# A change to a kernel

A Trainium2 kernel in Tile for eight cores. Each change is traced through the code before it is run; then its result is given, and at the end why.

## The inputs

From the reference program:

~~~python
kernel_name = 'mk_prb_d1_jaxref_r4_09bffb'
_drawn_inputs = setup_float32
def setup_float32(seed: int=0):
    np.random.seed(seed)
    _w = jnp.asarray
    def _L0_attn_setup():
        import jax, jax.numpy as jnp
        import numpy as np
        import math
        N_EMBD = 512
        N_HEADS = 16
        HEAD_DIM = N_EMBD // N_HEADS
        CTX = 512
        def alibi_bias(seq_len: int, n_heads: int) -> jnp.ndarray:
            i = jnp.arange(seq_len)[:, None]
            j = jnp.arange(seq_len)[None, :]
            pos = jnp.where(j <= i, (j - i).astype(jnp.float32), 0.0)
            slopes = 2.0 ** (-8.0 / jnp.arange(1, n_heads + 1, dtype=jnp.float32))
            return slopes[:, None, None] * pos[None, :, :]
        def causal_mask(seq_len: int) -> jnp.ndarray:
            i = jnp.arange(seq_len)[:, None]
            j = jnp.arange(seq_len)[None, :]
            return jnp.where(j > i, -jnp.inf, 0.0).astype(jnp.float32)
        key = jax.random.key(0)
        k_x, k_qkv, k_o = jax.random.split(key, 3)
        scale = 1.0 / math.sqrt(N_EMBD)
        x = jax.random.normal(k_x, (2, CTX, N_EMBD), dtype=jnp.float32)
        W_qkv = jax.random.normal(k_qkv, (N_EMBD, 3 * N_EMBD), dtype=jnp.float32) * scale
        W_o = jax.random.normal(k_o, (N_EMBD, N_EMBD), dtype=jnp.float32) * scale
        return {'x': x, 'W_qkv': W_qkv, 'W_o': W_o}
    _L0_attn_in = _L0_attn_setup()
    def _L0_ffn_setup():
        import jax, jax.numpy as jnp
        import numpy as np
        B, S, H, E = (4, 512, 512, 8)
        key = jax.random.key(0)
        k_x, k_wg, k_w, k_b = jax.random.split(key, 4)
        x = jax.random.normal(k_x, (B, S, H), dtype=jnp.float32)
        wg = jax.random.normal(k_wg, (H, E), dtype=jnp.float32) * (1.0 / np.sqrt(H))
        W = jax.random.normal(k_w, (E, H, H), dtype=jnp.float32) * (1.0 / np.sqrt(H))
        b = jax.random.normal(k_b, (E, H), dtype=jnp.float32) * 0.01
        return {'x': x, 'wg': wg, 'W': W, 'b': b}
    _L0_ffn_in = _L0_ffn_setup()
    _d = {'L0_attn_x': _L0_attn_in['x'], 'L0_attn_W_qkv': _L0_attn_in['W_qkv'], 'L0_attn_W_o': _L0_attn_in['W_o'], 'L0_ffn_wg': _L0_ffn_in['wg'], 'L0_ffn_W': _L0_ffn_in['W'], 'L0_ffn_b': _L0_ffn_in['b']}
    _x0 = _d['L0_attn_x']
    _d['L0_attn_x'] = jax.random.normal(jax.random.fold_in(jax.random.key(0), 1), (2, 2048, 512), dtype=_x0.dtype)
    del _x0
    return _d
def setup_float32(seed=0):
    import zlib
    import numpy as np
    out = dict(_drawn_inputs(seed))
    spreads = {}
    factors = {'L0_ffn_b': 8.0}
    for name, (base, spread) in spreads.items():
        noise = np.random.default_rng([zlib.crc32(name.encode()), seed]).standard_normal(out[name].shape)
        drawn = base * np.exp(spread * noise) if base else spread * noise
        out[name] = jnp.asarray(drawn.astype(out[name].dtype))
    for name, factor in factors.items():
        out[name] = (out[name] * factor).astype(out[name].dtype)
    return out
def setup_inputs():
    return {k: jnp.asarray(v).astype(jnp.bfloat16) for k, v in setup_float32(0).items()}
~~~

## The kernel

This version passes the check below. Parts that the changes do not touch are left out, as marked.

~~~python
import math
import ml_dtypes
import numpy as np
import concourse.bass as bass
import concourse.tile as tile
from concourse import mybir
dt = mybir.dt
BF, F32 = dt.bfloat16, dt.float32
AF = mybir.ActivationFunctionType
ALU = mybir.AluOpType
AX = mybir.AxisListType
G8 = [list(range(8))]
# ... lines 13 to 17 left out
def _pieces(v):
    out, r = [], np.float64(np.float32(v))
    for _ in range(3):
        p = np.float64(_bf(r).astype(np.float32))
        out.append(p)
# ... lines 23 to 43 left out
def kernel(tc: tile.TileContext, ins: dict, outs: list) -> None:
# ... lines 45 to 48 left out
    P = 128
# ... lines 50 to 66 left out
    from contextlib import ExitStack
    with ExitStack() as st:
        cst = st.enter_context(tc.sbuf_pool(name="cst", bufs=1))
        big = st.enter_context(tc.sbuf_pool(name="big", bufs=3))
        wk = st.enter_context(tc.sbuf_pool(name="wk", bufs=4))
        sm = st.enter_context(tc.sbuf_pool(name="sm", bufs=4))
        pp = st.enter_context(tc.sbuf_pool(name="pp", bufs=6))
        ps_s = st.enter_context(tc.psum_pool(name="ps_s", bufs=2))
        ps_a = st.enter_context(tc.psum_pool(name="ps_a", bufs=1))
        ps_o = st.enter_context(tc.psum_pool(name="ps_o", bufs=2))
# ... lines 77 to 79 left out
        b4 = (pidt // 4) * 4
        xl = cst.tile([P, 4, 512], BF, name="xl", tag="xl")
        xlv = x[bass.ds(pid // 4, 1), 0:512, :].rearrange("b (i p) d -> p (b i) d", p=P)
        xo = cst.tile([P, 4, 512], BF, name="xo")
        xv = x[bass.ds(pid // 4, 1), :, :].rearrange("b (g z j c) d -> j (b z) c g d", z=2, j=4, c=64)
        wq = cst.tile([P, 4, 3, P], BF, name="wq")
# ... lines 86 to 88 left out
        for s in range(3):
            nc.scalar.dma_start(out=wq[:, :, s, :], in_=wv[:, :, s, bass.ds((pida % 4) * P, P)])
        for z in range(2):
            nc.sync.dma_start(
                out=xo[64 * z : 64 * z + 64, 1, :],
                in_=xv[bass.ds(pid % 4, 1), z, :, 1, :].rearrange("a c d -> (a c) d"),
            )
        msk = cst.tile([P, 4], F32, name="msk")
        nc.scalar.dma_start(out=msk[:], in_=mkd[:, :])
        tab = [cst.tile([P, 2, 2048], BF, name=f"tab{i}") for i in range(2)]
        for i in range(2):
            (nc.vector if i % 2 else nc.gpsimd).memset(tab[i][:].bitcast(dt.uint32), 0)
        for i in range(2):
            for z in range(2):
                base = 64 * z + (32 if i % 2 == 0 else 0)
                nc.sync.dma_start(
                    out=tab[i][base : base + NR, :, :],
                    in_=tabs[bass.ds(pid % 4, 1), i, z, :, :, :].rearrange("a r s n -> (a r) s n"),
                )
        kst = cst.tile([P, 2, P], BF, name="kst")
        nc.scalar.dma_start(out=kst[:], in_=kdd[:, :, :])
        cau = cst.tile([P, P], BF, name="cau")
        nc.scalar.dma_start(out=cau[:], in_=czd[:, :])
        nc.sync.dma_start(out=xl[:, 2:4, :], in_=xlv[:, 2:4, :])
        for g in (2, 3, 0):
            for z in range(2):
                nc.sync.dma_start(
                    out=xo[64 * z : 64 * z + 64, g, :],
                    in_=xv[bass.ds(pid % 4, 1), z, :, g, :].rearrange("a c d -> (a c) d"),
                )
        ident = cst.tile([P, P], BF, name="ident")
        nc.gpsimd.memset(ident[:], 0.0)
        nc.gpsimd.affine_select(
            out=ident[:], in_=ident[:], compare_op=ALU.not_equal, fill=1.0,
            base=0, pattern=[[-1, P]], channel_multiplier=1,
        )
        wet = cst.tile([P, 4, 512], BF, name="wet", tag="xl")
        nc.sync.dma_start(out=wet[:], in_=we[0, :, :].rearrange("(t p) h -> p t h", p=P))
        wgt = cst.tile([P, 4, 8], BF, name="wgt")
        nc.sync.dma_start(out=wgt[:], in_=wg[:, :].rearrange("(k p) e -> p k e", p=P))
        ebt = cst.tile([P, 512], BF, name="ebt")
        nc.gpsimd.memset(ebt[:], 0.0)
        nc.sync.dma_start(out=ebt[0:8, :], in_=eb[:, :])
        wot = cst.tile([P, 4, 512], BF, name="wot")
        nc.sync.dma_start(out=wot[:], in_=wo[:, :].rearrange("(k p) o -> p k o", p=P))
        warm = sm.tile([P, 1], F32, name="warm", bufs=1)
        nc.gpsimd.memset(warm[:], 0.0)
        nc.scalar.activation(warm[:], warm[:], AF.Exp)
        nhalf = cst.tile([P, 4], F32, name="nhalf")
        nc.gpsimd.memset(nhalf[:], -0.5)
        def transpose4(src, dst, cp):
            pt = ps_o.tile([P, 4, P], BF, name="pt", tag="o")
            for k in range(4):
                nc.tensor.transpose(out=pt[:, k, :], in_=src[:, k * P : (k + 1) * P], identity=ident[:])
            cp(dst, pt[:])
        vcopy = lambda o, i: nc.vector.tensor_copy(o, i)
        scopy = lambda o, i: nc.scalar.copy(o, i)
        QT = [[cst.tile([P, 512], BF, name=f"q{g}{h}") for h in range(2)] for g in range(4)]
        KT = [[cst.tile([P, 512], BF, name=f"k{g}{h}") for h in range(2)] for g in range(4)]
        KD = [[cst.tile([P, 512], BF, name=f"kd{g}{h}") for h in range(2)] for g in range(4)]
        VT = [cst.tile([P, 4, 4, 33], BF, name=f"v{g}") for g in range(4)]
        for g in range(4):
            nc.gpsimd.memset(VT[g][:, :, :, 32:33], 1.0)
        xno = cst.tile([P, 4, 512], BF, name="xno")
        xoT = [cst.tile([P, 4, P], BF, name=f"xoT{g}") for g in range(4)]
        XL = [cst.tile([P, 4, 256], BF, name=f"XL{z}") for z in range(2)]
        XA = [None] + [big.tile([P, 8, 8, 64], BF, name=f"XA{g}", tag="b") for g in range(1, 4)]
        mv = cst.tile([P, 4, 2], F32, name="mv")
        rs = cst.tile([P, 4], F32, name="rs")
        mvl = cst.tile([P, 4, 2], F32, name="mvl")
        rsl = cst.tile([P, 4], F32, name="rsl")
        def stats(src, mv, rs, i):
            bs = sm.tile([P, 6], F32, name="bs")
            nc.vector.bn_stats(out=bs[:], in_=src[:, i, :])
            nc.vector.bn_aggr(out=mv[:, i, :], in_=bs[:])
            ve = sm.tile([P, 1], F32, name="ve")
            nc.vector.tensor_scalar_add(ve[:], mv[:, i, 1:2], 1e-5)
            nc.gpsimd.tensor_tensor(out=rs[:, i : i + 1], in0=ve[:], in1=nhalf[:, 0:1], op=ALU.pow)
        def apply(src, mv, rs, i, dst):
            nc.vector.tensor_scalar(
                out=dst, in0=src[:, i, :], scalar1=mv[:, i, 0:1], scalar2=rs[:, i : i + 1],
                op0=ALU.subtract, op1=ALU.mult,
            )
        def share_x(i):
            with tc.collective(replica_groups=G8, shared_outs=[XA[i][:]], sems=1) as cc:
                (recv,) = cc.sems
                inc = cc.remote_dma_broadcast_einops(
                    XA[i][:], xoT[i][:].rearrange("p k (z c) -> p (k z) c", z=2), remote_sem=recv,
                    repeat="R p k c -> S p k R c",
                )
                cc.wait_inc(recv, inc, acquire=[XA[i][:]])
        def qk_in(g, k, z):
            if g == 0:
                return XL[z][:, k, :]
            if z is None:
                return XA[g][:, 2 * k : 2 * k + 2, bass.ds(b4, 4), :].rearrange("p z r c -> p z (r c)")
        def v_in(g, k, i):
            z, h = i // 2, i % 2
# ... lines 187 to 218 stand in the diff
        class Attn:
            def __init__(self, t):
                self.t, self.g, self.c0 = t, t // 2, (t % 2) * 256
                others = [(m, h) for m in range(t) for h in range(2)]
                self.units = others[0:2] + [(t, 0), (t, 1)] + others[2:]
                self.P = {}
                self.acc = None
            def qk(self, n):
                m, half = self.units[n]
                diag = m == self.t
                g, c0 = self.g, self.c0
                S = ps_s.tile([P, 2, 512], F32, name="S")
                for j in range(2):
                    kb = 2 * m + j
                    parts = [(KT, 0, 256, j * 256)]
                    if diag:
                        parts = [(KD, 0, P, 0), (KT, P, P, P)] if j == 0 else [(KD, P, P, 256)]
                    for tb, q0, n_, c in parts:
                        for hh in range(2):
                            z = slice(64 * hh, 64 * hh + 64)
                            nc.tensor.matmul(
                                S[:, hh, c : c + n_],
                                tb[kb // 4][half][z, (kb % 4) * P : (kb % 4 + 1) * P],
                                QT[g][half][z, c0 + q0 : c0 + q0 + n_],
                                start=True, stop=True,
                            )
                w = 384 if diag else 512
                Pt = pp.tile([P, 2, 512], BF, name="Pt")
                nc.scalar.activation(Pt[:, :, 0:w], S[:, :, 0:w], AF.Exp)
                if diag:
                    dg = Pt[:].rearrange("p h (j c) -> p h j c", j=2)[:, :, :, 0:P]
                    nc.vector.tensor_tensor(
                        out=dg, in0=dg, in1=cau[:].unsqueeze(1).unsqueeze(1).to_broadcast([P, 2, 2, P]), op=ALU.min
                    )
                self.P[n] = Pt
            def pv(self, n):
                m, half = self.units[n]
                diag = m == self.t
                if self.acc is None:
                    self.acc = [ps_a.tile([P, 2, 4, 33], F32, name=f"acc{z}") for z in range(2)]
                    for z in range(2):
                        zs = slice(64 * z, 64 * z + 64)
                        nc.tensor.matmul(
                            self.acc[z][:], zer[zs, 0:P], zer[zs, :], start=True, stop=False, skip_group_check=True
                        )
                Pt = self.P.pop(n)
                for j in range(2):
                    kb = 2 * m + j
                    for hh in range(2):
                        head = half + 2 * hh
                        for qb in range(1 if diag and j else 0, 2):
                            c = 256 + (qb - 1) * P if diag and j else j * 256 + qb * P
                            for z in range(2):
                                zs = slice(64 * z, 64 * z + 64)
                                nc.tensor.matmul(
                                    self.acc[z][:, qb, head, :], Pt[zs, hh, c : c + P], VT[kb // 4][zs, kb % 4, head, :],
                                    start=False, stop=(n == len(self.units) - 1), skip_group_check=True,
                                )
            def norm(self):
                acc = self.acc
                o1 = wk.tile([P, 2, 4, 33], F32, name="o1", bufs=2)
                nc.vector.tensor_copy(o1[:], acc[1][:])
                o0 = wk.tile([P, 2, 4, 33], F32, name="o0", bufs=2)
# ... lines 282 to 288 stand in the diff
            def trans(self):
                pt = ps_o.tile([P, 2, P], BF, name="pty", tag="o")
                for qb in range(2):
                    nc.tensor.transpose(
                        out=pt[:, qb, :], in_=self.y[:, qb, :, :].rearrange("p h d -> p (h d)"), identity=ident[:]
                    )
                z = self.t % 2
                for d in range(2):
# ... lines 297 to 303 stand in the diff
        slot = cst.tile([P, 4], dt.int32, name="slot")
        ovi = cst.tile([P, 3], dt.int32, name="ovi")
        xsb = cst.tile([P, 11, 512], BF, name="xsb")
        xsd = nc.dram_tensor("xsd", [11 * P, 512], BF).ap()
        ysd = nc.dram_tensor("ysd", [11 * P, 512], BF).ap()
# ... lines 309 to 324 stand in the diff
        nc.gpsimd.memset(ones[:], 1.0)
        upr = cst.tile([P, P], BF, name="upr")
        nc.gpsimd.affine_select(
            out=upr[:], in_=ones[:], compare_op=ALU.is_gt, fill=0.0, base=0, pattern=[[1, P]], channel_multiplier=-1,
# ... lines 329 to 354 stand in the diff
                nc.vector.tensor_scalar_mul(lg[:, i, :], lg[:, i, :], rs[:, i : i + 1])
                nc.vector.max(out=mx[:, i, :], in_=lg[:, i, :])
                nc.vector.max_index(out=ix[:, i, :], in_max=mx[:, i, :], in_values=lg[:, i, :])
# ... lines 358 to 371 stand in the diff
                nc.tensor.matmul(
                    cum[:, i + 1 :, :], ones[:], oh[:, i : i + 1, :].to_broadcast([P, 3 - i, 8]),
                    start=False, stop=(i == 2),
                )
# ... lines 376 to 383 stand in the diff
            nc.vector.tensor_scalar(out=n8[:], in0=tot[:], scalar1=128.0, scalar2=None, op0=ALU.is_gt)
            for lim in (256.0, 384.0):
                nc.vector.scalar_tensor_tensor(
                    out=n8[:], in0=tot[:], scalar=lim, in1=n8[:], op0=ALU.is_gt, op1=ALU.add
                )
            nc.vector.tensor_copy(inc[:, 0:1], n8[:, 0:1])
            for e in range(1, 8):
                nc.vector.tensor_tensor(
                    out=inc[:, e : e + 1], in0=inc[:, e - 1 : e], in1=n8[:, e : e + 1], op=ALU.add
                )
            nc.vector.tensor_tensor(out=n8[:], in0=inc[:], in1=n8[:], op=ALU.subtract)
            nc.vector.tensor_tensor(
                out=m2[:], in0=oh[:], in1=n8[:].unsqueeze(1).to_broadcast([P, 4, 8]), op=ALU.mult
            )
            nc.vector.reduce_sum(out=xs[:], in_=m2[:], axis=AX.X)
            nc.vector.tensor_tensor(out=xs[:], in0=xs[:], in1=ixf[:], op=ALU.subtract)
            nc.vector.tensor_scalar(out=xs[:], in0=xs[:], scalar1=128.0, scalar2=896.0, op0=ALU.mult, op1=ALU.add)
            nc.vector.scalar_tensor_tensor(
                out=xs[:], in0=pos[:], scalar=128.0, in1=xs[:], op0=ALU.is_ge, op1=ALU.mult
            )
            nc.vector.tensor_tensor(out=xs[:], in0=xs[:], in1=pos[:], op=ALU.add)
            nc.vector.scalar_tensor_tensor(
                out=xs[:], in0=ixf[:], scalar=128.0, in1=xs[:], op0=ALU.mult, op1=ALU.add
            )
            nc.vector.tensor_copy(slot[:], xs[:])
            ov = nt("ov", [3, 8])
            ovs = nt("ovs", [3])
            nc.vector.tensor_tensor(
                out=ov[:], in0=inc[:].unsqueeze(1).to_broadcast([P, 3, 8]),
                in1=iota8[:, 0:3].unsqueeze(2).to_broadcast([P, 3, 8]), op=ALU.is_le,
            )
            nc.vector.reduce_sum(out=ovs[:], in_=ov[:], axis=AX.X)
            nc.vector.tensor_scalar(out=ovi[:], in0=ovs[:], scalar1=7.0, scalar2=None, op0=ALU.min)
            sc = []
            for i in range(4):
                d = nc.gpsimd.indirect_dma_start(
                    out=xsd[:, :], out_offset=bass.IndirectOffsetOnAxis(ap=slot[:, i : i + 1], axis=0),
                    in_=xno[:, i, :], in_offset=None,
                )
                for p in sc:
                    tc.declare_no_dep(d.ins, p.ins, reason="every token has a slot of its own")
                sc.append(d)
            for c in ((0, 4), (4, 8), (8, 11)):
                nc.sync.dma_start(
                    out=xsb[:, c[0] : c[1], :],
                    in_=xsd[c[0] * P : c[1] * P, :].rearrange("(s p) d -> p s d", p=P),
                )
            nc.vector.reduce_sum(out=ssum[:], in_=el[:], axis=AX.X)
            nc.vector.reciprocal(gate[:], ssum[:])
# ... lines 433 to 455 stand in the diff
        def combine():
            for i in range(4):
                yg = wk.tile([P, 512], BF, name="yg", bufs=2)
                nc.gpsimd.indirect_dma_start(
                    out=yg[:], out_offset=None, in_=ysd[:, :],
                    in_offset=bass.IndirectOffsetOnAxis(ap=slot[:, i : i + 1], axis=0),
                )
                nc.vector.scalar_tensor_tensor(
                    out=acc_m[:, i, :], in0=yg[:], scalar=gate[:, i : i + 1], in1=xo[:, i, :],
                    op0=ALU.mult, op1=ALU.add,
# ... lines 466 to 521 stand in the diff
            ats[0].qk(0)
# ... lines 523 to 573 stand in the diff
                        a, n = seq[i + d]
                        a.qk(n)
# ... lines 576 to 596 stand in the diff
~~~

## The check

Each version is built for the chip and then run in the instruction-level simulator with its race detector on. The run must end, and the outputs must be finite and agree with the reference within bounds. A version can fail by a data race, a semaphore race, a deadlock, NaN or inf, wrong values, a read of memory that it has not written, or a refusal by the build. The simulator fills memory that was never written with NaN and refuses most reads of bytes that still belong to an earlier tile. Tile gives a tile its slot at its first write; tiles of one tag take their slots in the order in which the code first writes them, while other ready work may be reordered; a deadlock over slots is found when the kernel is built.

## Change 1, to the kernel above

~~~diff
--- before.py
+++ after.py
@@ -187,32 +187,33 @@
             if g == 0:
                 return XL[z][:, k, h * P : (h + 1) * P]
             return XA[g][:, 2 * k + z, bass.ds(b4 + 2 * h, 2), :].rearrange("p r c -> p (r c)")
-        def prep(g, z=None):
+        def prep(g, s, z=None):
             lo, n = (0, 512) if z is None else (256 * z, 256)
-            for s, dst in ((0, QT[g]), (1, KT[g])):
+            if s < 2:
+                dst = (QT, KT)[s][g]
                 ps = ps_o.tile([P, n], F32, name="pqk", tag="o")
                 for k in range(4):
                     nc.tensor.matmul(ps[:], wq[:, k, s, :], qk_in(g, k, z), start=(k == 0), stop=(k == 3))
-                    yield n
                 for h in range(2):
                     nc.vector.scalar_tensor_tensor(
                         out=dst[h][:, lo : lo + n], in0=ps[:], scalar=msk[:, 2 * s + h : 2 * s + h + 1],
                         in1=tab[h][:, s, g * 512 + lo : g * 512 + lo + n], op0=ALU.mult, op1=ALU.add,
                     )
-                    if s:
-                        (nc.vector if z == 0 else nc.gpsimd).tensor_tensor(
+                if s:
+                    for h in range(2):
+                        nc.vector.tensor_tensor(
                             out=KD[g][h][:, lo : lo + n].rearrange("p (a c) -> p a c", c=P),
                             in0=dst[h][:, lo : lo + n].rearrange("p (a c) -> p a c", c=P),
                             in1=kst[:, h : h + 1, :].to_broadcast([P, n // P, P]), op=ALU.add,
                         )
+                return
             ps = ps_o.tile([P, n // P, 4, 32], F32, name="pv", tag="o")
             for i in range(n // P):
                 for k in range(4):
                     nc.tensor.matmul(
                         ps[:, i, :, :], v_in(g, k, lo // P + i), wq[:, k, 2, :], start=(k == 0), stop=(k == 3)
                     )
-                yield 512
-            (vcopy if g > 1 else scopy)(VT[g][:, lo // P : (lo + n) // P, :, 0:32], ps[:])
+            (scopy if g == 0 else vcopy)(VT[g][:, lo // P : (lo + n) // P, :, 0:32], ps[:])
         zer = cst.tile([P, 264], BF, name="zer")
         nc.gpsimd.memset(zer[:], 0.0)
         yT = [cst.tile([P, 2, 4, 2, 64], BF, name=f"yT{g}") for g in range(4)]
@@ -282,7 +283,7 @@
                 nc.vector.tensor_tensor(out=o0[:], in0=acc[0][:], in1=o1[:], op=ALU.add)
                 rec = sm.tile([P, 2, 4, 1], F32, name="rec")
                 nc.vector.reciprocal(rec[:], o0[:, :, :, 32:33])
-                self.y = wk.tile([P, 2, 4, 32], BF, name="y")
+                self.y = wk.tile([P, 2, 4, 32], BF, name="y", bufs=2)
                 nc.vector.tensor_tensor(
                     out=self.y[:], in0=o0[:, :, :, 0:32], in1=rec[:].to_broadcast([P, 2, 4, 32]), op=ALU.mult
                 )
@@ -297,7 +298,7 @@
                     nc.vector.tensor_copy(
                         yT[self.g][:, d, :, z, :], pt[:].rearrange("p a (h c) -> p (a h) c", c=64)
                     )
-        Wall = cst.tile([P, 8, 2048], BF, name="Wall")
+        Wall = [cst.tile([P, 8, 512], BF, name=f"Wall{k}") for k in range(4)]
         wT = cst.tile([P, 4, 512], BF, name="wT")
         acc_m = cst.tile([P, 4, 512], F32, name="acc_m")
         gate = cst.tile([P, 4], F32, name="gate")
@@ -309,16 +310,17 @@
         zx = cst.tile([P, 512], BF, name="zx")
         nc.gpsimd.memset(zx[:], 0.0)
         combT = cst.tile([P, 512], BF, name="combT")
-        def share_w():
+        def share_w(k):
+            pt = ps_o.tile([P, 4, P], BF, name="pt", tag="o")
             for tt in range(4):
-                transpose4(wet[:, tt, :], wT[:, :, tt * P : (tt + 1) * P], scopy)
-                yield 512
-            with tc.collective(replica_groups=G8, shared_outs=[Wall[:]], sems=1, stream="w") as cc:
+                nc.tensor.transpose(out=pt[:, tt, :], in_=wet[:, tt, k * P : (k + 1) * P], identity=ident[:])
+            nc.vector.tensor_copy(wT[:, k, :], pt[:].rearrange("p a b -> p (a b)"))
+            with tc.collective(replica_groups=G8, shared_outs=[Wall[k][:]], sems=1) as cc:
                 (recv,) = cc.sems
                 inc = cc.remote_dma_broadcast_einops(
-                    Wall[:], wT[:].rearrange("p k o -> p (k o)"), remote_sem=recv, repeat="R p f -> S p R f"
-                )
-                cc.wait_inc(recv, inc, acquire=[Wall[:]])
+                    Wall[k][:], wT[:, k, :], remote_sem=recv, repeat="R p f -> S p R f"
+                )
+                cc.wait_inc(recv, inc, acquire=[Wall[k][:]])
         iota8 = cst.tile([P, 8], F32, name="iota8")
         nc.gpsimd.iota(iota8[:], pattern=[[1, 8]], base=0, channel_multiplier=0, allow_small_or_imprecise_dtypes=True)
         ones = cst.tile([P, P], BF, name="ones")
@@ -329,26 +331,24 @@
         )
         cb = cst.tile([P, 4, P], BF, name="cb")
         nc.gpsimd.memset(cb[:], 0.0)
-        def route():
+        nt = lambda n, sh, d=F32: sm.tile([P] + sh, d, name=n, bufs=1)
+        sgs, nmean, ixf, ssum = nt("sgs", [8]), nt("nmean", [4]), nt("ixf", [4]), nt("ssum", [4])
+        lg, mx, ix, el = nt("lg", [4, 8]), nt("mx", [4, 8]), nt("ix", [4, 8], dt.uint32), nt("el", [4, 8])
+        oh = nt("oh", [4, 8], BF)
+        xrs = [None] * 4
+        def route_t(i):
+            xrs[i] = wk.tile([P, 4, P], BF, name="xr", bufs=4)
+            transpose4(xo[:, i, :], xrs[i][:], vcopy)
+        def route_l():
             sg = ps_o.tile([P, 8], F32, name="sg", tag="o")
             for k in range(4):
                 nc.tensor.matmul(sg[:], ones[:], wgt[:, k, :], start=(k == 0), stop=(k == 3))
-            sgs = sm.tile([P, 8], F32, name="sgs", bufs=1)
             nc.vector.tensor_copy(sgs[:], sg[:])
-            nmean = sm.tile([P, 4], F32, name="nmean", bufs=1)
             nc.vector.tensor_scalar_mul(nmean[:], mv[:, :, 0], -1.0)
-            lg = sm.tile([P, 4, 8], F32, name="lg", bufs=1)
-            mx = sm.tile([P, 4, 8], F32, name="mx", bufs=1)
-            ix = sm.tile([P, 4, 8], dt.uint32, name="ix", bufs=1)
-            ixf = sm.tile([P, 4], F32, name="ixf", bufs=1)
-            ssum = sm.tile([P, 4], F32, name="ssum", bufs=1)
             for i in range(4):
-                xr = wk.tile([P, 4, P], BF, name="xr", bufs=2)
-                transpose4(xo[:, i, :], xr[:], vcopy)
-                yield 512
                 pl = ps_o.tile([P, 8], F32, name="pl", tag="o")
                 for k in range(4):
-                    nc.tensor.matmul(pl[:], xr[:, k, :], wgt[:, k, :], start=(k == 0), stop=(k == 3))
+                    nc.tensor.matmul(pl[:], xrs[i][:, k, :], wgt[:, k, :], start=(k == 0), stop=(k == 3))
                 nc.vector.scalar_tensor_tensor(
                     out=lg[:, i, :], in0=sgs[:], scalar=nmean[:, i : i + 1], in1=pl[:], op0=ALU.mult, op1=ALU.add
                 )
@@ -358,14 +358,13 @@
             nmx = sm.tile([P, 4, 1], F32, name="nmx", bufs=1)
             nc.vector.tensor_copy(ixf[:], ix[:, :, 0])
             nc.vector.tensor_copy(nmx[:], mx[:, :, 0:1])
-            oh = sm.tile([P, 4, 8], BF, name="oh", bufs=1)
             nc.vector.tensor_tensor(
                 out=oh[:], in0=iota8[:].unsqueeze(1).to_broadcast([P, 4, 8]),
                 in1=ixf[:].unsqueeze(2).to_broadcast([P, 4, 8]), op=ALU.is_equal,
             )
             nc.vector.tensor_tensor(out=lg[:], in0=lg[:], in1=nmx[:].to_broadcast([P, 4, 8]), op=ALU.subtract)
-            el = sm.tile([P, 4, 8], F32, name="el", bufs=1)
             nc.scalar.activation(el[:], lg[:], AF.Exp)
+        def route_c():
             cum = ps_o.tile([P, 4, 8], F32, name="cum", tag="o")
             nc.tensor.matmul(cum[:], upr[:], oh[:], start=True, stop=False)
             for i in range(3):
@@ -376,8 +375,6 @@
             tot = ps_o.tile([P, 8], F32, name="tot", tag="o")
             for i in range(4):
                 nc.tensor.matmul(tot[:], ones[:], oh[:, i, :], start=(i == 0), stop=(i == 3))
-            yield 128
-            nt = lambda n, sh: sm.tile([P] + sh, F32, name=n, bufs=1)
             n8, inc, m1, m2, pos, xs = nt("n8", [8]), nt("inc", [8]), nt("m1", [4, 8]), nt("m2", [4, 8]), nt("pos", [4]), nt("xs", [4])
             nc.vector.tensor_tensor(out=m1[:], in0=oh[:], in1=cum[:], op=ALU.mult)
             nc.vector.reduce_sum(out=pos[:], in_=m1[:], axis=AX.X)
@@ -433,23 +430,23 @@
             nc.vector.tensor_tensor(
                 out=cb[:, :, 0:8], in0=oh[:], in1=gate[:].unsqueeze(2).to_broadcast([P, 4, 8]), op=ALU.mult
             )
+        def route_b():
             for i in range(4):
                 pt = ps_o.tile([P, P], BF, name="ptc", tag="o")
                 nc.tensor.transpose(out=pt[:], in_=cb[:, i, :], identity=ident[:])
                 nc.vector.tensor_copy(combT[:, i * P : (i + 1) * P], pt[:])
-                yield 128
+        xts = [None] * 11
+        def expert_t(c):
+            xts[c] = wk.tile([P, 4, P], BF, name="xt", bufs=2)
+            transpose4(xsb[:, c, :], xts[c][:], vcopy)
         def expert(c):
-            xt = wk.tile([P, 4, P], BF, name="xt", bufs=2)
-            transpose4(xsb[:, c, :], xt[:], vcopy)
-            yield 512
+            xt = xts[c]
             if c >= 8:
                 oe = nc.tensor.value_load(ovi[0:1, c - 8 : c - 7], min_val=0, max_val=7)
             ps = ps_o.tile([P, 512], F32, name="pm", tag="o")
             for k in range(4):
-                ks = slice(k * 512, (k + 1) * 512)
-                w = Wall[:, c, ks] if c < 8 else Wall[:, bass.ds(oe, 1), ks].rearrange("p a f -> p (a f)")
+                w = Wall[k][:, c, :] if c < 8 else Wall[k][:, bass.ds(oe, 1), :].rearrange("p a f -> p (a f)")
                 nc.tensor.matmul(ps[:], xt[:, k, :], w, start=(k == 0), stop=(k == 3))
-                yield 512
             ys = wk.tile([P, 512], BF, name="ys", bufs=2)
             nc.vector.tensor_copy(ys[:], ps[:])
             nc.sync.dma_start(out=ysd[c * P : (c + 1) * P, :], in_=ys[:])
@@ -466,56 +463,62 @@
                 )
         ov = out[:, :, :].rearrange("b (g z j c) d -> g z c b j d", z=2, j=4, c=64)
         yrs = [None] * 4
-        def exchange(g):
-            yr = yrs[g] = wk.tile([P, 8, P], BF, name=f"yr{g}", bufs=1)
-            with tc.collective(replica_groups=G8, shared_outs=[yr[:]], sems=1) as cc:
+        def exchange(g, z=None):
+            if yrs[g] is None:
+                yrs[g] = wk.tile([P, 8, 2, 64], BF, name=f"yr{g}", bufs=1)
+                if z == 0:
+                    nc.vector.memset(yrs[g][:, :, 1, :], 0.0)
+            yr = yrs[g][:].rearrange("p r z c -> p r (z c)") if z is None else yrs[g][:, :, z, :]
+            src = yT[g][:].rearrange("p b j z c -> p (b j) (z c)")
+            if z is not None:
+                src = yT[g][:].rearrange("p b j z c -> p (b j) z c")[:, :, z, :]
+            with tc.collective(replica_groups=G8, shared_outs=[yr], sems=1) as cc:
                 (recv,) = cc.sems
-                inc = cc.remote_dma_broadcast_einops(
-                    yr[:], yT[g][:].rearrange("p b j z c -> p (b j) (z c)"), remote_sem=recv, rearrange="R p S f -> S p R f"
-                )
-                cc.wait_inc(recv, inc, acquire=[yr[:]])
-        def finish(g):
+                inc = cc.remote_dma_broadcast_einops(yr, src, remote_sem=recv, rearrange="R p S f -> S p R f")
+                cc.wait_inc(recv, inc, acquire=[yr])
+        def finish(g, z=None):
             yr = yrs[g]
+            zs = [0, 1] if z is None else [z]
+            ps_ = slice(64 * zs[0], 64 * zs[-1] + 64)
             ps = ps_o.tile([P, 512], F32, name="pwo", tag="o")
             nc.tensor.matmul(ps[:], combT[:, g * P : (g + 1) * P], ebt[:], start=True, stop=False)
             for q in range(4):
                 nc.tensor.matmul(
-                    ps[:], yr[:, bass.ds(b4 + q, 1), :].rearrange("p a c -> p (a c)"), wot[:, q, :],
+                    ps[:], yr[:, bass.ds(b4 + q, 1), :, :].rearrange("p a z c -> p (a z c)"), wot[:, q, :],
                     start=False, stop=(q == 3),
                 )
-                yield 512
-            og = wk.tile([P, 512], BF, name=f"og{g}", bufs=1)
-            nc.vector.tensor_tensor(out=og[:], in0=ps[:], in1=acc_m[:, g, :], op=ALU.add)
+            og = wk.tile([P, 512], BF, name="og", bufs=2)
+            nc.vector.tensor_tensor(out=og[ps_, :], in0=ps[ps_, :], in1=acc_m[ps_, g, :], op=ALU.add)
             oa = big.tile([P, 8, 512], BF, name="oa", tag="b")
-            with tc.collective(replica_groups=G8, shared_outs=[oa[:]], sems=1) as cc:
+            with tc.collective(replica_groups=G8, shared_outs=[oa[ps_, :, :]], sems=1) as cc:
                 (recv,) = cc.sems
-                inc = cc.remote_dma_broadcast_einops(oa[:], og[:], remote_sem=recv, repeat="R p f -> S p R f")
-                cc.wait_inc(recv, inc, acquire=[oa[:]])
+                inc = cc.remote_dma_broadcast_einops(
+                    oa[ps_, :, :], og[ps_, :], remote_sem=recv, repeat="R p f -> S p R f"
+                )
+                cc.wait_inc(recv, inc, acquire=[oa[ps_, :, :]])
             for b in range(2):
-                for z in range(2):
+                for zz in zs:
                     nc.sync.dma_start(
-                        out=ov[g, z, :, b, :, :], in_=oa[64 * z : 64 * z + 64, 4 * b : 4 * b + 4, :]
+                        out=ov[g, zz, :, b, :, :], in_=oa[64 * zz : 64 * zz + 64, 4 * b : 4 * b + 4, :]
                     )
-        done = set()
         def tr_local(i):
             xn = wk.tile([P, 512], BF, name="xnl", bufs=2)
             apply(xl, mvl, rsl, i, xn[:])
             transpose4(xn[:], XL[i // 2][:, :, (i % 2) * P : (i % 2 + 1) * P], scopy)
         def tr_own(i):
-            apply(xo, mv, rs, i, xno[:, i, :])
             transpose4(xno[:, i, :], xoT[i][:], scopy)
-            if i:
-                share_x(i)
+            share_x(i)
         ats = [Attn(t) for t in range(8)]
         E = mybir.EngineType
-        with tc.manual_schedule(engines={E.PE, E.DVE, E.Activation, E.Pool}):
+        with tc.manual_schedule(engines={E.PE, E.DVE, E.Activation}):
             stats(xl, mvl, rsl, 0)
             stats(xl, mvl, rsl, 1)
             tr_local(0)
             tr_local(1)
             stats(xo, mv, rs, 1)
-            for _ in prep(0, 0):
-                pass
+            for s in range(3):
+                prep(0, s, 0)
+            apply(xo, mv, rs, 1, xno[:, 1, :])
             tr_own(1)
             stats(xl, mvl, rsl, 2)
             stats(xl, mvl, rsl, 3)
@@ -523,51 +526,44 @@
             ats[0].qk(1)
             tr_local(2)
             tr_local(3)
-            for _ in prep(0, 1):
-                pass
+            for i in (2, 3, 0):
+                stats(xo, mv, rs, i)
+            for s in range(3):
+                prep(0, s, 1)
             ats[0].pv(0)
             ats[0].pv(1)
+            apply(xo, mv, rs, 2, xno[:, 2, :])
+            tr_own(2)
             ats[0].norm()
-            stats(xo, mv, rs, 2)
-            tr_own(2)
-            ats[0].trans()
-        def chain():
-            yield from prep(1)
-            done.add("prep1")
-            yield from share_w()
-            for i in (3, 0):
-                stats(xo, mv, rs, i)
-                tr_own(i)
-                yield 512
-            nc.sync.dma_start(
-                out=xsd[:, :].rearrange("(s p) d -> p s d", p=P), in_=zx[:].unsqueeze(1).to_broadcast([P, 11, 512])
-            )
-            yield from prep(2)
-            done.add("prep2")
-            yield from route()
-            yield from prep(3)
-            done.add("prep3")
-            for c in range(11):
-                yield from expert(c)
-            combine()
-            yield 0
-            for g in range(3):
-                yield from finish(g)
-        work = chain()
-        rate = [2100, 2100, 2300, 2300, 1700, 1700, 1700, 1700]
-        debt = 0
-        def fill(cols, until=None):
-            nonlocal debt
-            debt += cols
-            while debt > 0 or (until and until not in done):
-                c = next(work, None)
-                if c is None:
-                    debt = 0
-                    break
-                debt -= c
+            apply(xo, mv, rs, 3, xno[:, 3, :])
+            apply(xo, mv, rs, 0, xno[:, 0, :])
+        nc.sync.dma_start(
+            out=xsd[:, :].rearrange("(s p) d -> p s d", p=P), in_=zx[:].unsqueeze(1).to_broadcast([P, 11, 512])
+        )
         seq = [(a, n) for a in ats[1:] for n in range(len(a.units))]
+        plan = {
+            0: [(ats[0].trans,), (prep, 1, 0), (prep, 1, 1)],
+            1: [(prep, 1, 2), (route_t, 0), (route_t, 1), (share_w, 0)],
+            2: [(route_t, 2), (route_t, 3), (share_w, 1)],
+            3: [(route_l,), (prep, 2, 0), (share_w, 2)],
+            4: [(route_c,), (prep, 2, 1), (prep, 2, 2), (share_w, 3)],
+            5: [(tr_own, 3)],
+            6: [(route_b,)],
+            9: [(prep, 3, 0)],
+            10: [(prep, 3, 1)],
+            11: [(prep, 3, 2)],
+        }
+        add = lambda p, *task: plan.setdefault(p, []).append(task)
+        for c in range(11):
+            add(9 + c, expert_t, c)
+            add(10 + c, expert, c)
+        add(22, combine)
+        add(23, finish, 0)
+        add(25, finish, 1)
+        add(27, finish, 2)
+        add(31, finish, 3, 0)
         with tc.manual_schedule(engines={E.PE, E.Pool}):
-            pend = None
+            pend = []
             for i in range(0, len(seq) + 2, 2):
                 for d in range(2):
                     if i + d < len(seq):
@@ -576,21 +572,21 @@
                     if i + d >= 2:
                         a, n = seq[i + d - 2]
                         a.pv(n)
+                for a in pend:
+                    a.trans()
+                    if a.g == 3:
+                        exchange(3, a.t % 2)
+                    elif a.t % 2:
+                        exchange(a.g)
+                pend = []
                 if i >= 2:
                     a, n = seq[i - 1]
                     if n == len(a.units) - 1:
                         a.norm()
-                        pend = a
-                nxt = seq[i + 2] if i + 2 < len(seq) else None
-                if i < len(seq):
-                    fill(rate[seq[i][0].t], until=f"prep{nxt[0].g}" if nxt and nxt[1] == 0 and nxt[0].t % 2 == 0 else None)
-                if pend is not None:
-                    pend.trans()
-                    if pend.t % 2:
-                        exchange(pend.g)
-                    pend = None
-            for _ in work:
-                pass
-            for g in (3,):
-                for _ in finish(g):
-                    pass
+                        pend = [a]
+                for task in plan.get(i // 2, ()):
+                    task[0](*task[1:])
+            for a in pend:
+                a.trans()
+                exchange(3, 1)
+            finish(3, 1)
~~~

### Trace

1. Hunks in order.
   - `prep(g, s, z)` becomes a plain function. KD adds move to VectorE, and the `pv` copy picks ScalarE only for g == 0.
   - `y` drops to two slots.
   - `Wall` splits into four `[P, 8, 512]` tiles, and `share_w(k)` sends one each without `stream="w"`.
   - `route` splits into `route_t`, `route_l`, `route_c` and `route_b`. `xr` gets four slots, and small `sm` tiles are created outside.
   - `expert_t` and `expert` separate.
   - `exchange` and `finish` gain `z`. `yr` becomes `[P, 8, 2, 64]` with a memset half, and `og` shares one tag of two slots.
   - `tr_own` loses its apply. The first block drops Pool from its manual engines.
   - A `plan` replaces the generator, and `pend` becomes a list.

2. Step numbers. `ats[1:]` have 4, 6, 8, 10, 12, 14 and 16 units, 70 in all, so i // 2 runs 0 to 35. Scores for t start at steps 0, 2, 5, 9, 14, 20 and 27. Each last `pv` and its `norm` come at 2, 5, 9, 14, 20, 27 and 35. `trans` follows at 3, 6, 10, 15, 21, 28, and after the loop for t = 7.

3. Are Q, K and V ready under that order?
   - Group 1 is first needed at step 2. `(prep, 1, 0), (prep, 1, 1)` sit at 0, and V at 1.
   - Group 2 is needed at 9 and prepared at 3 and 4.
   - Group 3 is needed at 20 and prepared at 9 to 11.
   - XA[1] and XA[2] are sent in the first block, and XA[3] by `(tr_own, 3)` at step 5.
   - Group 0 uses XL, both halves made in the first block.
   - `prep(0, s, 0)` covers columns 0 to 255, all that `ats[0]`, with units (0,0) and (0,1), needs.
   
   Every producer is written ahead of its consumer on PE.

4. Who writes `xno` now? `apply(xo, mv, rs, 1, ...)` precedes `tr_own(1)`, and 2 precedes `tr_own(2)`. 3 and 0 end the first block, after `for i in (2, 3, 0): stats(...)`. The scatter in `route_c` therefore reads four written rows. `tr_own(0)` is never called, so `xoT[0]` is neither written nor read, and `XA[0]` is `None`. That is consistent.

5. `prep` operands. `in0=ps[:]` is the only PSUM input of the scalar_tensor_tensor; `tab` is SBUF. The KD add reads SBUF `dst` and `kst`, both from partition 0, so the two-quadrant hazard has no place. `vcopy` moves `[P, 4, 4, 32]` PSUM into `VT[g]` columns 0 to 31; the ones column is a separate memset. PSUM space is S four banks, acc two, "o" two: eight, unchanged.

6. `share_w(k)` layout. The old code put block (tt, k) of `wet`, transposed, at `wT[:, k, tt*P:]`. The new `pt[:, tt, :]` comes from `wet[:, tt, k*P:]` and is copied flat to `wT[:, k, :]`: the same bytes. `Wall[k][:, c, :]` then equals the old `Wall[:, c, ks]`. For c >= 8 the dynamic slice gives `[P, 1, 512]`, flattened to 512. All four sends occur at steps 1 to 4; the first expert is at 10. Without `stream="w"` they join the other collectives, in one program order on every core. The internals of `tc.collective` are not printed, and the Trainium skill does not say how streams pair.

7. Routing. `route_t` 0 and 1 at step 1, and 2 and 3 at step 2, fill four `xr` slots held until `route_l` at 3. `bufs=4` covers exactly that. `oh`, `el`, `ixf` and `ssum` are written in `route_l` and read in `route_c` at 4. `cum` and `tot` occupy both "o" slots, with no third PSUM tile requested before the VectorE reads of them, and those reads await no later PE work. `cb` is ready for `route_b` at 6. The zero fill of `xsd` is issued before all scatters and touches the same DRAM tensor, so Tile orders it; the declared exemptions are only between scatters.

8. Experts. At step 10 the list is prep(3,1), expert(0), expert_t(1). `expert(c)` runs at 10 + c, after `expert_t(c)` at 9 + c. At most two `xt` tiles are live, matching `bufs=2`. `expert(10)` is at 20 and `combine` at 22. Each `ysd` chunk is written before the gathers, and `acc_m` before `finish(0)` at 23.

9. Slots and space. `xr` adds 2 KiB; `og` falls from four 1 KiB tiles to two; `y` loses 1 KiB; `Wall` and `yr` keep their sizes. No growth in total. Slots of `y`: written at `norm`, consumed at the next step's `trans`, so two suffice. Tag "b": `oa` of `finish(0)` takes the slot of XA[1], last read at step 1; `finish(3, 0)` waits for the output DMAs of `finish(0)`. There is no cycle. Third "og": it waits for the first send, which needs nothing later.

10. The split exchange of group 3. At step 28 `exchange(3, 0)` allocates `yr3`, zeros `[:, :, 1, :]`, and receives z = 0. `yT[3][..., 0, :]` was just written by `trans` of t = 6. At 31 `finish(3, 0)` reads both halves as lhsT, with z the higher part of the 128 columns: output partitions 0 to 63 are real, and 64 to 127 are bias plus zero products. Only `ps[ps_, :]` with 0 to 63 is read. Could unwritten memory enter? The memset closes it.

11. Could a peer's z = 1 data overwrite the half that this core still reads in `finish(3, 0)`? `exchange(3, 1)` follows that matmul in program order and names the region in `shared_outs=[yr]`. A collective carries ready signals that peers wait for, and this core's signal depends on the prior memset and PE reads. The line `with tc.collective(replica_groups=G8, shared_outs=[yr], sems=1) as cc:` closes it, provided that partial regions are tracked as such. z = 0 stays in place, so `finish(3, 1)` gets all four q blocks complete.

12. Half-partition `finish`. The add on 64:128 has all operands starting at partition 64: legal. The send reads `og[64:128]` only, the half just written; the output DMA reads only `64*zz` rows of the received `oa` half. z = 0 and z = 1 cover all outputs of g = 3 once. For g < 3, `zs = [0, 1]` gives the slice 0:128.

13. Pool order. In the first block Pool is left to Tile; it holds `pow` and the two sends. `ve` has four slots, and `pow` depends only on VectorE and a memset. In the second block Pool runs sends, scatters and gathers in code order. The scatter needs VectorE results of the same step, and gathers need experts of steps up to 20. `exchange(2)` at 21 comes before `combine` at 22 and needs only `trans`. No backward wait appears.

14. Is `acc` reuse safe? `norm` of t comes in the step of its last `pv`; the zero matmul of t + 1 comes a step later, and Tile makes PE wait for both VectorE reads.

15. Forecast: no fault found. The riskiest new access is the remote write into `yrs[3][:, :, 1, :]` after the memset and the PE read, closed by `shared_outs=[yr]`. What remains open is how the builder treats partial-tile collectives and the merged stream. The expectation is a pass.

Verdict before the run: it passes the check (chance of passing: 82 in 100).

### Result

The version passed the check.

## Why change 1 passed

A near version read memory that it had not written, or went out of bounds:

~~~text
concourse.bass_interp.WorkerFailure: Worker process crashed during simulation: 2 (exit code 1), 3 (exit code 1), 5 (exit code 1), 6 (exit code 1), 8 (exit code 1)
Worker 2 raised RuntimeError: Attempt to read data for sbuf tensor xno_206 (id: 49) accessed memory that's uninitialized
(The other workers' errors are in this exception's `raised`, and on stderr.)
~~~

From that version to this one:

~~~diff
--- before.py
+++ after.py
@@ -507,5 +507,4 @@
             transpose4(xn[:], XL[i // 2][:, :, (i % 2) * P : (i % 2 + 1) * P], scopy)
         def tr_own(i):
-            apply(xo, mv, rs, i, xno[:, i, :])
             transpose4(xno[:, i, :], xoT[i][:], scopy)
             share_x(i)
@@ -520,4 +519,5 @@
             for s in range(3):
                 prep(0, s, 0)
+            apply(xo, mv, rs, 1, xno[:, 1, :])
             tr_own(1)
             stats(xl, mvl, rsl, 2)
@@ -533,6 +533,8 @@
             ats[0].pv(0)
             ats[0].pv(1)
+            apply(xo, mv, rs, 2, xno[:, 2, :])
             tr_own(2)
             ats[0].norm()
+            apply(xo, mv, rs, 3, xno[:, 3, :])
             apply(xo, mv, rs, 0, xno[:, 0, :])
         nc.sync.dma_start(
~~~

The place most easily broken is `xno[:, 3, :]`. `route_c` stands in the plan at step 4, and its loop `for i in range(4)` scatters `in_=xno[:, i, :]`, so all four rows are read there. The task `(tr_own, 3)` stands one step later, at 5.

In the near version the write stood inside `tr_own`, as `apply(xo, mv, rs, i, xno[:, i, :])`. Row 0 had its own apply in the first block, but row 3 was written only at step 5. The scatter therefore came first in the code. Tile orders a read behind writes already traced; a later write gives the read nothing to wait for. The run stopped on `sbuf tensor xno_206` as uninitialized. The message names the tensor but not the instruction; in the code the scatter of row 3 is the only read of `xno` that stands before its write.

The passing version takes the apply out of `tr_own` and puts `apply(xo, mv, rs, 3, xno[:, 3, :])` in the first block. It follows `for i in (2, 3, 0): stats(xo, mv, rs, i)` and precedes the whole plan. `tr_own(3)` then only transposes and sends.

The deciding rule, that memory must be written before it is read, comes from the check and the message; the order comes from the code.

The trace in hindsight. Step 4 decided it: it placed the applies of rows 3 and 0 at the end of the first block and concluded that "The scatter in `route_c` therefore reads four written rows." That is the risk on which the near version failed, although step 15 ranked the write into `yrs[3]` as riskier.

Step 7 is false in one detail: `ssum` is not written in `route_l`. It is only created before it, and `nc.vector.reduce_sum(out=ssum[:], in_=el[:], axis=AX.X)` writes it in `route_c`, just ahead of its reader, so the forecast is not affected. The unit counts, the schedule steps and the slot sums recount as stated.

Steps 6 and 11 leaned on the builder: how sends without `stream="w"` pair, and whether `shared_outs=[yr]` tracks part of a tile. The result settles both doubts for the simulator only; it shows nothing about the chip.

To carry over. When a helper that also writes a buffer is moved to a later place in a hand-written schedule, list every reader of that buffer, scatters included, and check that each row is written earlier in the code than its first reader.
